# Residual convolution, layer normalisation, graph attention and expert-gated MLP

A Trainium2 kernel in raw Bass, and a series of changes to it. Each change is traced through the code, then its result is given.

The first block normalises and quantises sixteen images, convolves them with a residual add, normalises again and projects tokens into node rows, while the edges are sorted in the same loops. PE accumulates in the PSUM tensors `A` and `C` of four banks each, ACT and DVE evacuate them, and the sync queue streams images through the pairs `X`, `Q` and `D`. The second block gathers node rows by edge into `gath`, forms attention weights, scatters sums into `acc` and runs the expert MLP beside it. The third block multiplies the MLP results by the gates and adds the saved residual. Each engine runs its own stream, ordered by semaphore counts; on DVE, `L` also waits for each instruction it wraps.

## The inputs

The reference program's inputs, by name, type and shape:

~~~text
x: float32 [16, 64, 56, 56]
L0_conv_weight: float32 [64, 64, 3, 3]
L0_conv_bias: float32 [64]
L0_ffn_W_gat: float32 [64, 16]
L0_ffn_att_src: float32 [4, 4]
L0_ffn_att_dst: float32 [4, 4]
L0_ffn_b_gat: float32 [16]
L0_ffn_ln_gamma: float32 [16]
L0_ffn_ln_beta: float32 [16]
L0_ffn_W1: float32 [4, 64, 128]
L0_ffn_b1: float32 [4, 128]
L0_ffn_W2: float32 [4, 128, 64]
L0_ffn_b2: float32 [4, 64]
L0_ffn_edge_index: int32 [2, 262144]
~~~

## The kernel

This version passes the check below. Parts that the changes do not touch are left out, as marked.

~~~python
from contextlib import ExitStack, contextmanager
import concourse.bass as bass
from concourse import mybir
F32 = mybir.dt.float32
BF16 = mybir.dt.bfloat16
I32 = mybir.dt.int32
U32 = mybir.dt.uint32
U16 = mybir.dt.uint16
ALU = mybir.AluOpType
ACT = mybir.ActivationFunctionType
AX = mybir.AxisListType
P = 128
B, CH, HGT, WID = 16, 64, 56, 56
HALF_ROWS = HGT // 2
HALF = HALF_ROWS * WID
CHUNKS = 4
CHUNK = HALF // CHUNKS
CHUNK_ROWS = HALF_ROWS // CHUNKS
TAPS = 9
M = B * HGT * WID
TOK = 112
TOK_TILES = HALF // TOK
GROUP = 36
FLAT = B * CH * HGT * WID
GROUPS_P = -(-FLAT // (GROUP * P))
QCHUNKS = 17
QGROUPS = GROUPS_P // QCHUNKS
FLAT_P = GROUPS_P * GROUP
assert QCHUNKS * QGROUPS == GROUPS_P
MAGIC = 1.5 * 2.0 ** 23
TINY = 2.0 ** -100
EXP_BITS = 0x7F800000
INV_BITS = 0x7F000000
EDGES = 262144
ECOLS = EDGES // P
HEADS, DIM = 4, 4
FEAT = HEADS * DIM
ROW = FEAT + 2 * HEADS
VALS = FEAT + HEADS
BLK = 1024
BLK_BITS, LO_BITS = 10, 7
HI = BLK // P
NB = M // BLK
NQ = M // P
SORT_TILES = 64
SG = ECOLS // SORT_TILES
STEP = 32
RUN = 4
RUN_BITS = 2
FIELDS = 4
RUN_COLS = -(-((P * SORT_TILES + NB * (RUN - 1)) // RUN) // P)
SLOT_COLS = RUN_COLS * RUN
U = 4
UNIT_RUN_BITS = 7
UG = 4
G = UG * U
BUFS = 2
UNROLL = 4
MAX_UNITS = (EDGES + SG * NB * (RUN - 1) + NB * (U * P - RUN)) // (U * P)
NG = -(-MAX_UNITS // (UG * UNROLL)) * UNROLL
TILES = NG * G
ID_W = -(-NG * UG // P)
PLACES = TILES // RUN
ALL_PLACES = PLACES + SG * RUN_COLS
assert 1 << RUN_BITS == RUN and 1 << UNIT_RUN_BITS == U * P // RUN == P
BLKS = NB + 1
EXPERTS, HID = 4, 128
GQ = 8
PAIR_Q = 2 * HGT * WID // P
class Signal:
    def __init__(self, sem):
        self.sem, self.base, self.k = sem, 0, 0
    @property
    def value(self):
        return self.base + self.k
def link(eng, instr, sig):
    instr.then_inc(sig.sem, 1)
    sig.k += 1
    eng.wait_ge(sig.sem, sig.value)
def hold(eng, sem, value, turns):
    eng.wait_ge(sem, value)
    eng.sem_inc(turns, 1)
@contextmanager
def rolled(eng, start, stop, sig, per_trip):
    first = sig.value
    with eng.Fori(start, stop) as i:
        sig.base, sig.k = (i - start) * per_trip + first, 0
        yield i
        assert sig.k == per_trip, sig.k
    sig.base, sig.k = first + (stop - start) * per_trip, 0
def build(nc, x, conv_w, conv_b, w_gat, att_src, att_dst, b_gat, ln_g, ln_b, w1, b1, w2, b2, edges, out):
    ctx = ExitStack()
    with ctx:
        def sb(name, shape, dt=F32):
            return ctx.enter_context(nc.sbuf_tensor(name, shape, dt))
        def sems(names):
            return {n: ctx.enter_context(nc.semaphore(n)) for n in names.split()}
        def dram(name, shape, dt=F32):
            return nc.dram_tensor(name, shape, dt).ap()
# ... lines 100 to 130 left out
        A = ctx.enter_context(nc.psum_tensor("A", [P, 4, 512], F32))
        C = ctx.enter_context(nc.psum_tensor("C", [P, 4, 512], F32))
        with ExitStack() as ph:
            def tb(name, shape, dt=F32):
                return ph.enter_context(nc.sbuf_tensor(name, shape, dt))
# ... lines 136 to 141 left out
            X, D = [], []
# ... lines 143 to 145 left out
            S = tb("S", [P, CHUNKS, CHUNK])
            Q = [tb(f"Q{k}", [P, HALF_ROWS + 2, WID + 2], BF16) for k in range(2)]
# ... lines 148 to 150 left out
            QN = QGROUPS * GROUP
            F = [X[k].rearrange("p c n -> p (c n)")[:, 0:QN].rearrange("p (g e) -> p g e", e=GROUP) for k in range(2)]
# ... lines 153 to 201 left out
            sent = [ctx.enter_context(nc.semaphore(f"sent{k}")) for k in range(2)]
            block = ph.enter_context(nc.Block())
            def pixels(t, b, h):
                return t.rearrange("b c (s r) w -> b s c (r w)", s=2)[b, h]
# ... lines 206 to 210 left out
            WEIGHT_LOADS = 2 + 2 + 2 + 2 + 3 + 2 + 1 + 1 + 2
            @block.sync
            def _(sp):
# ... lines 214 to 228 left out
                for k in range(2):
                    sp.dma_start(b2s[k * CH:(k + 1) * CH, :], b2.rearrange("(j k) c -> k c j", k=2)[k], allow_slow_non_contiguous=True).then_inc(s["weights_loaded"], 16)
                sp.wait_ge(s["const_ready"], 1)
                sp.dma_start(xn_d[FLAT:P * FLAT_P].rearrange("(k n) -> k n", k=1), zero_row[0:1, 0:P * FLAT_P - FLAT]).then_inc(s["xn_pad"], 16)
                def load_x(b, k):
                    for h in range(2):
                        sp.dma_start(X[k][h * CH:(h + 1) * CH].rearrange("p c n -> p (c n)"), pixels(x, b, h)).then_inc(s[f"x_loaded{k}"], 16)
                def store_normed(i, k, more):
                    hold(sp, s["normed"], i * 2 + k + 1, s["sp_turns"])
                    for h in range(2):
# ... lines 239 to 252 left out
                def load_f(j, k):
                    sp.dma_start(F[k], xn_flat[:, j]).then_inc(s[f"f_loaded{k}"], 16)
                def store_q(i, k, more):
                    hold(sp, s["quantised"], i * 2 + k + 1, s["sp_turns"])
                    sp.dma_start(xq_flat[:, i * 2 + k], Fq[k]).then_inc(s[f"q_stored{k}"], 16)
                    if more:
                        load_f(i * 2 + k + 2, k)
# ... lines 260 to 266 left out
                for k in range(2):
                    sp.wait_ge(s[f"q_stored{k}"], (QCHUNKS + 1 - k) // 2 * 16)
                def load_c(b, k):
                    for h in range(2):
                        r = 0 if h == 0 else HALF_ROWS - 1
                        sp.dma_start(Q[k][h * CH:(h + 1) * CH, 1 - h:1 - h + HALF_ROWS + 1, 1:WID + 1],
                                     xq_img[b, :, r:r + HALF_ROWS + 1, :]).then_inc(s[f"c_loaded{k}"], 16)
                        sp.dma_start(X[k][h * CH:(h + 1) * CH].rearrange("p c n -> p (c n)"), pixels(x, b, h)).then_inc(s[f"c_loaded{k}"], 16)
                def store_rows(b):
                    hold(sp, s["rows_ready"], b + 1, s["sp_turns"])
                    for h in range(2):
                        sp.dma_start(node_img[b, h], rows[:, :, h * ROW:(h + 1) * ROW]).then_inc(s["rows_stored"], 16)
                def store_pair(i, more):
                    for k in range(2):
                        b = i * 2 + k
                        hold(sp, s["summed"], b + 1, s["sp_turns"])
                        sp.dma_start(x1_d[bass.ds(b * CHUNKS, CHUNKS)].rearrange("c p n -> p c n"), X[k]).then_inc(s[f"x1_stored{k}"], 16)
                        if not (isinstance(b, int) and b == 0):
                            store_rows(b - 1)
                        hold(sp, s["tokens_ready"], b + 1, s["sp_turns"])
                        sp.dma_start(t_d[bass.ds(b * CHUNKS, CHUNKS)].rearrange("c p n -> p c n"), D[k]).then_inc(s[f"t_stored{k}"], 16)
                        if more:
                            hold(sp, s[f"x1_stored{k}"], i * 16 + 16, s["sp_turns"])
                            load_c(b + 2, k)
                for k in range(2):
                    load_c(k, k)
                store_pair(0, True)
                with sp.Fori(1, B // 2 - 1) as i:
                    store_pair(i, True)
                store_pair(B // 2 - 1, False)
                store_rows(B - 1)
                for k in range(2):
                    sp.wait_ge(s[f"x1_stored{k}"], B // 2 * 16)
                    sp.wait_ge(s[f"t_stored{k}"], B // 2 * 16)
                sp.wait_ge(s["rows_stored"], B * 32)
                sp.wait_ge(s["blk_stored"], 16)
            @block.gpsimd
            def _(pool):
# ... lines 305 to 352 left out
                for k in range(2):
                    pool.wait_ge(sent[k], SG // 2 * RUN_COLS * 16)
            def mean_of(pe, src_t, done):
                for c in range(CHUNKS):
                    mm = pe.matmul(A[:, c, 0:CHUNK], halves[:], src_t[:, c, :], start=True, stop=True)
                mm.then_inc(done, 1)
            VAR_AT = 512 - 2 * TOK_TILES
            def variance_of(pe, k, done):
                squares = S[:].rearrange("p c n -> p (c n)")
                for j in range(TOK_TILES):
                    mm = pe.matmul(C[0:TOK, k, VAR_AT + j * 2:VAR_AT + (j + 1) * 2], squares[:, j * TOK:(j + 1) * TOK],
                                   halves[:].rearrange("p (h c) -> p h c", h=2)[:, :, 0], start=True, stop=True)
                mm.then_inc(done, 1)
            def spread_rstd(pe, done):
                for j in range(TOK_TILES):
                    for h in range(2):
                        mm = pe.matmul(A[h * CH:(h + 1) * CH, j // 4, (j % 4) * TOK:(j % 4 + 1) * TOK],
                                       rstd[:, j, h:h + 1].broadcast_to([TOK, CH]), ident[0:TOK, 0:TOK], start=True, stop=True)
                mm.then_inc(done, 1)
            @block.tensor
            def _(pe):
# ... lines 374 to 376 left out
                for k in range(4):
                    pe.matmul(A[:, k, 0:n], below[:], flat_count[:, k * n:(k + 1) * n], start=True, stop=True)
                    mm = pe.matmul(C[:, k, 0:n], ones[:], flat_count[:, k * n:(k + 1) * n], start=True, stop=True)
                mm.then_inc(s["prefix_ready"], 1)
                pe.wait_ge(s["w_blocks"], 1)
                for t in range(TAPS):
                    mm = pe.transpose(C[:].bitcast(BF16)[:, t // 4, (t % 4) * P:(t % 4 + 1) * P], cw_bd[:, t, :], ident_h[:])
                mm.then_inc(s["w_turned"], 1)
                pe.wait_ge(s["w_ready"], 1)
                def sort_step(g, k, j):
                    if j == 0 and not (isinstance(g, int) and g < 2):
                        pe.wait_ge(s["group_out"], g - 1)
                    pe.wait_ge(s["spread_steps"], g * 2 + j + 1)
                    fields = wide_rec[:, j].rearrange("p v c t -> p (v c) t")
                    for t in range(STEP):
                        mm = pe.matmul(C[:, k, 0:FIELDS * SLOT_COLS], hot_lo[:, j, :, t], fields[:, :, t],
                                       start=(j == 0 and t == 0), stop=(j == 1 and t == STEP - 1))
                    mm.then_inc(s["step_sums"], 1)
                def norm_pair(i):
                    for k in range(2):
                        b = i * 2 + k
                        if not (isinstance(b, int) and b == 0):
                            pe.wait_ge(s["normed"], b)
                        pe.wait_ge(s[f"x_loaded{k}"], i * 32 + 32)
                        mean_of(pe, X[k], s["mean_ready"])
                        pe.wait_ge(s["squared"], b + 1)
                        variance_of(pe, k, s["var_ready"])
                        pe.wait_ge(s["rstd_ready"], b + 1)
                        spread_rstd(pe, s["rstd_spread"])
                norm_pair(0)
                with pe.Fori(1, B // 2) as i:
                    norm_pair(i)
                for k in range(2):
# ... lines 410 to 415 left out
                def convolve(i, k):
                    pe.wait_ge(s[f"c_loaded{k}"], i * 64 + 64)
                    for c in range(CHUNKS):
                        for t in range(TAPS):
                            r0 = c * CHUNK_ROWS + t // 3
                            mm = pe.matmul(A[:, c, 0:CHUNK], cw_t[:, t, :], Q[k][:, r0:r0 + CHUNK_ROWS, t % 3:t % 3 + WID],
                                           start=(t == 0), stop=(t == TAPS - 1))
                    mm.then_inc(s["conv_done"], 1)
                def project(b, k):
                    if not (isinstance(b, int) and b == 0):
                        pe.wait_ge(s["rows_ready"], b)
                    tokens = D[k].rearrange("p c n -> p (c n)")
                    for j in range(TOK_TILES):
                        mm = pe.matmul(C[0:TOK, 2 + j // 7, (j % 7) * 2 * ROW:(j % 7 + 1) * 2 * ROW],
                                       tokens[:, j * TOK:(j + 1) * TOK], proj[:].rearrange("p s f -> p (s f)"), start=True, stop=True)
                    mm.then_inc(s["projected"], 1)
                def image_pair(i, last=False):
                    for k in range(2):
                        b, g = i * 2 + k, i * 2 + k + SG // 2
                        pe.wait_ge(s["summed"], b + 1)
                        mean_of(pe, X[k], s["mean2_ready"])
                        if not (isinstance(b, int) and b == 0):
                            project(b - 1, 1 - k)
                        pe.wait_ge(s["squared2"], b + 1)
                        variance_of(pe, 1 - k, s["var2_ready"])
                        sort_step(g, k, 0)
                        pe.wait_ge(s["rstd2_ready"], b + 1)
                        spread_rstd(pe, s["rstd2_spread"])
                        pe.wait_ge(s["tokens_ready"], b + 1)
                        if not (last and k == 1):
                            convolve(i + k, 1 - k)
                        sort_step(g, k, 1)
# ... lines 448 to 454 left out
            def _(act):
                act.wait_ge(s["const_ready"], 1)
                act.wait_ge(s["blocks_ready"], 1)
                act.dma_start(blk_d.rearrange("(p k) -> p k", p=P), unit_blk_i[:]).then_inc(s["blk_stored"], 16)
                def group_out(i, k):
                    act.wait_ge(s["step_sums"], i * 4 + k * 2 + 2)
                    if not (isinstance(i, int) and i == 0):
                        act.wait_ge(sent[k], i * (RUN_COLS * 16))
                    act.copy(run_slots[:, k].rearrange("p c v -> p v c"),
                             C[:, k, 0:FIELDS * SLOT_COLS].rearrange("p (v c) -> p v c", v=FIELDS)).then_inc(s["group_out"], 1)
                def deviations(eps, k, ready):
                    act.activation(dev[:].rearrange("p j h -> p (j h)"), C[0:TOK, k, VAR_AT:VAR_AT + 2 * TOK_TILES], ACT.Sqrt, bias=eps[0:TOK]).then_inc(ready, 1)
                with act.Fori(0, B // 2) as i:
                    for k in range(2):
                        act.wait_ge(s["centred"], i * 2 + k + 1)
                        act.activation(S[:], D[k], ACT.Square).then_inc(s["squared"], 1)
                        act.wait_ge(s["var_ready"], i * 2 + k + 1)
                        deviations(eps_c, k, s["deviated"])
                for k in range(2):
                    group_out(0, k)
                with act.Fori(1, SG // 4) as i:
                    for k in range(2):
                        group_out(i, k)
                def rows_out(b):
                    act.wait_ge(s["projected"], b + 1)
                    if not (isinstance(b, int) and b == 0):
                        act.wait_ge(s["rows_stored"], b * 32)
                    act.copy(rows[:].rearrange("p (k j) f -> p k (j f)", k=2), C[0:TOK, 2:4, 0:14 * ROW]).then_inc(s["rows_ready"], 1)
                def image_pair(i):
                    for k in range(2):
                        b = i * 2 + k
                        act.wait_ge(s["centred2"], b + 1)
                        act.activation(S[:], D[k], ACT.Square).then_inc(s["squared2"], 1)
                        if not (isinstance(b, int) and b == 0):
                            rows_out(b - 1)
                        act.wait_ge(s["var2_ready"], b + 1)
                        deviations(eps_t, 1 - k, s["deviated2"])
                        group_out(i + SG // 4, k)
                image_pair(0)
                with act.Fori(1, B // 2) as i:
                    image_pair(i)
                rows_out(B - 1)
            @block.vector
            def _(dve):
                step = Signal(s["vstep"])
                def L(instr):
                    link(dve, instr, step)
                dve.wait_ge(s["edges_loaded"], 32)
                field_i = run[:].bitcast(I32)
                L(dve.tensor_scalar(field_i, dst[:], BLK_BITS, None, ALU.arith_shift_right))
                L(dve.tensor_copy(blk_h[:], field_i))
                for b in range(NB):
                    L(dve.tensor_scalar(mask_h[:], blk_h[:], float(b), None, ALU.is_equal))
                    L(dve.tensor_reduce(count[:, b, :], mask_h[:].rearrange("p (g t) -> p g t", g=SG), AX.X, ALU.add))
                dve.engine_nop().then_inc(s["counted"], 1)
                by_step = field_i.rearrange("p (n t) -> p n t", t=STEP)
                L(dve.tensor_scalar(field_i, src[:], 8, None, ALU.arith_shift_right))
                L(dve.tensor_copy(rec[:, :, 0, :], by_step))
                L(dve.tensor_scalar(field_i, src[:], 255, None, ALU.bitwise_and))
                L(dve.tensor_copy(rec[:, :, 1, :], by_step))
# ... lines 515 to 519 left out
                def banks(t):
                    return t.rearrange("p (k n) -> p k n", k=4)
# ... lines 522 to 571 left out
                    def over(v, n):
                        return v.rearrange("p (k t) -> p k t", k=1).broadcast_to([P, n, STEP])
# ... lines 574 to 592 left out
                SORT_LINKS = 2 * 2 + 6
                def quantise(vals, whole, quant, n):
                    def wide(v):
                        return v.rearrange("p (n k) -> p n k", k=1).broadcast_to([P, n, GROUP])
# ... lines 597 to 631 left out
                def norm_pair(i):
                    for k in range(2):
                        b = i * 2 + k
                        dve.wait_ge(s["mean_ready"], b + 1)
                        if not (isinstance(i, int) and i == 0):
                            dve.wait_ge(s[f"xn_stored{k}"], i * 32)
                        dve.tensor_tensor(D[k], X[k], A[:, :, 0:CHUNK], ALU.subtract).then_inc(s["centred"], 1)
                        rank(b * per_image)
                        dve.wait_ge(s["deviated"], b + 1)
                        dve.reciprocal(rstd[:], dev[:]).then_inc(s["rstd_ready"], 1)
                        rank(b * per_image + 1)
                        dve.wait_ge(s["rstd_spread"], b + 1)
                        scale(D[k], s["normed"])
                        for r in range(2, per_image):
                            rank(b * per_image + r)
# ... lines 647 to 674 left out
                def image_pair(i):
                    for k in range(2):
                        b = i * 2 + k
                        one_hot_step(i + SG // 4, k, 0)
                        dve.wait_ge(s["conv_done"], b + 1)
                        dve.scalar_tensor_tensor(out=X[k], in0=A[:, :, 0:CHUNK], scalar=cbias[:], in1=X[k],
                                                 op0=ALU.add, op1=ALU.add).then_inc(s["summed"], 1)
                        spread_step(i + SG // 4, k, 0)
                        dve.wait_ge(s["mean2_ready"], b + 1)
                        if not (isinstance(i, int) and i == 0):
                            dve.wait_ge(s[f"t_stored{k}"], i * 16)
                        dve.tensor_tensor(D[k], X[k], A[:, :, 0:CHUNK], ALU.subtract).then_inc(s["centred2"], 1)
                        group_places(i + SG // 4, k)
                        dve.wait_ge(s["deviated2"], b + 1)
                        dve.reciprocal(rstd[:], dev[:]).then_inc(s["rstd2_ready"], 1)
                        one_hot_step(i + SG // 4, k, 1)
                        spread_step(i + SG // 4, k, 1)
                        dve.wait_ge(s["rstd2_spread"], b + 1)
                        scale(D[k], s["tokens_ready"])
# ... lines 694 to 696 left out
        with ExitStack() as ph:
            def tb(name, shape, dt=F32):
                return ph.enter_context(nc.sbuf_tensor(name, shape, dt))
# ... lines 700 to 717 left out
            adst = tb("adst", [P, G, HEADS])
            shift = tb("shift", [P, G, HEADS])
            logit = tb("logit", [P, G, HEADS])
            weight = tb("weight", [P, G, HEADS])
            vals = tb("vals", [P, G, VALS])
            spread = tb("spread", [P, G, HI, VALS])
            gate_rows = tb("gate_rows", [GQ * 3 * EXPERTS, 4, P], BF16)
            T = tb("T", [P, CHUNK])
            hid = tb("hid", [P, CHUNK])
            mlp = tb("mlp", [P, 2, 2, CHUNK])
            s = sems(
                "nodes_loaded sorted_loaded src_ready vstep2 amax_rows amax_turned amax_diag amax_spread self_logits self_weights "
                "lo_hot_ready dst_rows_ready turned turned_copied picked_ready picked_read logits_ready weights_ready rows_used "
                "spread_ready scattered places_ready pool_turns2 sp_turns2 act_turns2 "
                "t_loaded0 t_loaded1 t_used0 t_used1 hidden gelu_ready pair_done pair_out "
                "squares_ready sqvar_ready sqrt_ready exp_in exp_ready gates_split gates_turned gates_copied gates_stored"
            )
            mlp_stored = [ctx.enter_context(nc.semaphore(f"mlp_stored{h}")) for h in range(2)]
            gathered = [ctx.enter_context(nc.semaphore(f"gathered{k}")) for k in range(BUFS)]
            gate_stored = [ctx.enter_context(nc.semaphore(f"gate_stored{k}")) for k in range(4)]
            block = ph.enter_context(nc.Block())
            parts = nodes[:].rearrange("p q f -> p (q f)")[:, 0:NQ * 3 * EXPERTS // 2].bitcast(BF16).rearrange("p (q e) -> p q e", e=3 * EXPERTS)
            def over_nodes(v, n):
                return v.rearrange("p (k f) -> p k f", k=1).broadcast_to([P, NQ, n])
            def bank_of(u):
                return 1 + u // 2, u % 2 * HI * VALS
            def unit_blocks(eng, g):
                return nc.values_load_multi_w_load_instructions(
                    blk_row[0:1, bass.ds(g * UG, UG)], engines=[eng.engine], min_val=0, max_val=NQ - HI,
                    skip_runtime_bounds_check_because="the blocks are clamped to the last one where they are made")[1]
            MLP_CHUNKS = B * CHUNKS
            MLP_TRIPS = MLP_CHUNKS * 2 // UNROLL
            TRIPS = NG // UNROLL
            assert MLP_TRIPS < TRIPS
            @block.sync
            def _(sp):
                sp.dma_start(srt[:].rearrange("p c k -> p (c k)"), edge_d.rearrange("(p n) e -> p (n e)", p=P)[:, 0:TILES * FIELDS]).then_inc(s["sorted_loaded"], 16)
                sp.dma_start(blk_row[:], blk_d.rearrange("(k n) -> k n", k=1)).then_inc(s["sorted_loaded"], 16)
                for k in range(4):
                    n = NQ // 4
                    sp.dma_start(nodes[:, k * n:(k + 1) * n, :], node_d.rearrange("(q l) f -> l q f", l=P)[:, k * n:(k + 1) * n, :]).then_inc(s["nodes_loaded"], 16)
                for h in range(2):
                    sp.dma_start(T[h * CH:(h + 1) * CH], t_d[0, h * CH:(h + 1) * CH]).then_inc(s[f"t_loaded{h}"], 16)
                with sp.Fori(1, MLP_CHUNKS) as m:
                    for h in range(2):
                        hold(sp, s[f"t_used{h}"], m, s["sp_turns2"])
                        sp.dma_start(T[h * CH:(h + 1) * CH], t_d[m, h * CH:(h + 1) * CH]).then_inc(s[f"t_loaded{h}"], 16)
                for k in range(NQ // GQ):
                    sp.wait_ge(s["gates_copied"], k + 1)
                    sp.dma_start(gate_d[k].rearrange("q e l -> (q e) l"), gate_rows[:, k % 4, :]).then_inc(gate_stored[k % 4], 16)
                for k in range(4):
                    sp.wait_ge(gate_stored[k], 16 * len(range(k, NQ // GQ, 4)))
            @block.gpsimd
            def _(pool):
                step = Signal(s["places_ready"])
                pool.wait_ge(s["src_ready"], 1)
                def gather(i, k):
                    if not (isinstance(i, int) and i == 0):
                        pool.wait_ge(s["rows_used"], (i - 1) * BUFS + k + 1)
                    link(pool, pool.tensor_copy(places[:, k, :].bitcast(I32), src_no[:, bass.ds((i * BUFS + k) * G, G)]), step)
                    pool.sem_inc(s["pool_turns2"], 1)
                    for j in range(G):
                        pool.indirect_dma_start(gath[:, k, j, :], None, node_d,
                                                bass.IndirectOffsetOnAxis(ap=places[:, k, j:j + 1], axis=0)).then_inc(gathered[k], 16)
                for k in range(BUFS):
                    gather(0, k)
                with rolled(pool, 1, NG // BUFS, step, BUFS) as i:
                    for k in range(BUFS):
                        gather(i, k)
            @block.scalar
            def _(act):
# ... lines 789 to 797 left out
                def weigh(g):
                    act.wait_ge(s["logits_ready"], g + 1)
                    act.activation(weight[:], logit[:], ACT.Exp).then_inc(s["weights_ready"], 1)
                def gelu(m, h, e):
                    v = (m * 2 + h) * EXPERTS + e
                    act.wait_ge(s["hidden"], v + 1)
                    act.activation(hid[:], A[:, 2, 0:CHUNK], ACT.Gelu, bias=b1s[:, e:e + 1]).then_inc(s["gelu_ready"], 1)
                def pair_out(m, h, j):
                    if j == 0 and not (isinstance(m, int) and m == 0):
                        act.wait_ge(mlp_stored[h], m * 16)
                    act.wait_ge(s["pair_done"], (m * 2 + h) * 2 + j + 1)
                    act.activation(mlp[:, h, j, :], A[:, 3, 0:CHUNK], ACT.Identity, bias=b2s[:, j:j + 1]).then_inc(s["pair_out"], 1)
                    if j == 1:
                        act.wait_ge(s["pair_out"], (m * 2 + h) * 2 + 2)
# ... lines 812 to 870 left out
            def _(pe):
# ... lines 872 to 959 left out
                for k in range(NQ // GQ):
                    if k == 0:
                        pe.wait_ge(s["gates_split"], 1)
                    if k >= 4:
                        pe.wait_ge(s["gates_copied"], k - 3)
                    pe.transpose(A[0:GQ * 3 * EXPERTS, k % 4, 0:P // 2].bitcast(BF16), parts[:, k * GQ:(k + 1) * GQ, :].rearrange("p q e -> p (q e)"), ident_h[:]).then_inc(s["gates_turned"], 1)
            @block.vector
            def _(dve):
                step = Signal(s["vstep2"])
                def L(instr):
                    link(dve, instr, step)
                dve.wait_ge(s["sorted_loaded"], 32)
                dve.scalar_tensor_tensor(out=src_no[:], in0=srt[:, :, 0], scalar=256.0, in1=srt[:, :, 1], op0=ALU.mult, op1=ALU.add).then_inc(s["src_ready"], 1)
                dve.wait_ge(s["nodes_loaded"], 64)
                a_src, a_dst = nodes[:, :, FEAT:FEAT + HEADS], nodes[:, :, FEAT + HEADS:ROW]
                dve.tensor_reduce(amax[:], a_src.rearrange("p q f -> p f q"), AX.X, ALU.max).then_inc(s["amax_rows"], 1)
                dve.wait_ge(s["amax_turned"], 1)
                L(dve.tensor_reduce(amax_t[:], C[0:HEADS, 1, 0:P], AX.X, ALU.max))
                dve.tensor_scalar(amax_d[:], ident[0:HEADS, 0:HEADS], amax_t[:], None, ALU.mult).then_inc(s["amax_diag"], 1)
                dve.wait_ge(s["amax_spread"], 1)
                L(dve.tensor_copy(amax[:], A[:, 3, 0:HEADS]))
                def leaky(out_t, v):
                    return dve.scalar_tensor_tensor(out=out_t, in0=v, scalar=0.2, in1=v, op0=ALU.mult, op1=ALU.max)
# ... lines 983 to 988 left out
                L(dve.tensor_copy(acc[:, :, FEAT:VALS], nb[:]))
                for h in range(HEADS):
                    L(dve.tensor_tensor(acc[:, :, h * DIM:(h + 1) * DIM], nodes[:, :, h * DIM:(h + 1) * DIM],
                                        nb[:, :, h:h + 1].broadcast_to([P, NQ, DIM]), ALU.mult))
                def per_edge(v):
                    return v.rearrange("p (k f) -> p k f", k=1).broadcast_to([P, G, HEADS])
                def one_hots(g, k):
                    L(dve.tensor_tensor(hi_hot[:, k], lane[:, 1:HI + 1].rearrange("p (k h) -> p k h", k=1).broadcast_to([P, G, HI]),
                                        hi[:, bass.ds(g * G, G)].rearrange("p (t k) -> p t k", k=1).broadcast_to([P, G, HI]), ALU.is_equal))
                    dve.tensor_tensor(lo_hot[:, k], lane[:].rearrange("p (k h) -> p k h", k=1).broadcast_to([P, G, P]),
                                      lo[:, bass.ds(g * G, G)].rearrange("p (t k) -> p t k", k=1).broadcast_to([P, G, P]),
                                      ALU.is_equal).then_inc(s["lo_hot_ready"], 1)
                def logits(g, i, k):
                    dve.wait_ge(s["picked_ready"], g * 2 + 2)
                    dve.tensor_tensor(picked[:], C[:, 0, 0:G * HI * HEADS].rearrange("p (t h f) -> p t f h", t=G, h=HI),
                                      hi_hot[:, k].rearrange("p t (k h) -> p t k h", k=1).broadcast_to([P, G, HEADS, HI]),
                                      ALU.mult).then_inc(s["picked_read"], 1)
                    dve.wait_ge(s["picked_read"], g + 1)
                    L(dve.tensor_reduce(adst[:], picked[:], AX.X, ALU.add))
                    L(dve.tensor_tensor(shift[:], adst[:], per_edge(amax[:]), ALU.add))
                    L(leaky(shift[:], shift[:]))
                    dve.wait_ge(gathered[k % BUFS], (i * (UNROLL // BUFS) + k // BUFS + 1) * (G * 16))
                    L(dve.tensor_tensor(adst[:], adst[:], gath[:, k % BUFS, :, FEAT:FEAT + HEADS], ALU.add))
                    L(leaky(adst[:], adst[:]))
                    dve.tensor_tensor(logit[:], adst[:], shift[:], ALU.subtract).then_inc(s["logits_ready"], 1)
                def add_up(g):
                    qs = unit_blocks(dve, g)
                    for u in range(UG):
                        bank, at = bank_of(u)
                        if u % 2 == 0:
                            dve.wait_ge(s["scattered"], g * 2 + bank)
                        here = acc[:, bass.ds(qs[u], HI), :]
                        L(dve.tensor_tensor(here, here, C[:, bank, at:at + HI * VALS].rearrange("p (h v) -> p h v", h=HI), ALU.add))
                def spread_out(g, k):
# ... lines 1023 to 1029 left out
                    dve.tensor_tensor(spread[:], hi_hot[:, k].rearrange("p t (h k) -> p t h k", k=1).broadcast_to([P, G, HI, VALS]),
                                      vals[:].rearrange("p t (k v) -> p t k v", k=1).broadcast_to([P, G, HI, VALS]),
                                      ALU.mult).then_inc(s["spread_ready"], 1)
                def body(i, k, last=False):
                    g = i * UNROLL + k
                    left = UNROLL - 1 - k if last else UNROLL
                    spread_out(g, k)
                    if left >= 2:
                        one_hots(g + 2, (k + 2) % UNROLL)
                    if left >= 1:
                        logits(g + 1, i + (k + 1) // UNROLL, (k + 1) % UNROLL)
                    add_up(g)
                one_hots(0, 0)
                one_hots(1, 1)
                logits(0, 0, 0)
                with rolled(dve, 0, TRIPS - 1, step, UNROLL * (5 + UG + 2)) as i:
                    for k in range(UNROLL):
                        body(i, k)
                for k in range(UNROLL):
                    body(TRIPS - 1, k, True)
# ... lines 1050 to 1058 left out
                L(dve.tensor_scalar(na[:, :, 1], na[:, :, 0], 1.0 / FEAT, None, ALU.mult))
                dve.tensor_tensor(dev, dev, na[:, :, 1:2].broadcast_to([P, NQ, FEAT]), ALU.subtract).then_inc(s["squares_ready"], 1)
                dve.wait_ge(s["sqvar_ready"], 1)
                dve.tensor_reduce(na[:, :, 0], agg, AX.X, ALU.add).then_inc(s["squares_ready"], 1)
                dve.wait_ge(s["sqrt_ready"], 1)
                L(dve.reciprocal(na[:, :, 2], na[:, :, 1]))
# ... lines 1065 to 1079 left out
                L(dve.tensor_reduce(top, na[:], AX.X, ALU.max))
                dve.tensor_tensor(nb[:], na[:], acc[:, :, EXPERTS:EXPERTS + 1].broadcast_to([P, NQ, EXPERTS]), ALU.subtract).then_inc(s["exp_in"], 1)
                dve.wait_ge(s["exp_ready"], 1)
                L(dve.tensor_scalar(rank, rank, 1.5, None, ALU.is_lt))
# ... lines 1084 to 1090 left out
                        L(dve.tensor_copy(part, nb[:]))
                        L(dve.tensor_tensor(nb[:], nb[:], part, ALU.subtract))
                    else:
                        dve.tensor_copy(part, nb[:]).then_inc(s["gates_split"], 1)
                for k in range(NQ // GQ):
                    dve.wait_ge(s["gates_turned"], k + 1)
                    if k >= 4:
                        dve.wait_ge(gate_stored[k % 4], 16 * (k // 4))
                    dve.tensor_copy(gate_rows[:, k % 4, :], A[0:GQ * 3 * EXPERTS, k % 4, 0:P // 2].bitcast(BF16)).then_inc(s["gates_copied"], 1)
        with ExitStack() as ph:
            def tb(name, shape, dt=F32):
                return ph.enter_context(nc.sbuf_tensor(name, shape, dt))
            gate_t = tb("gate_t", [3 * EXPERTS, 2, PAIR_Q, P], BF16)
            NBUF, AHEAD = 8, 6
            mlp = tb("mlp3", [P, NBUF, 2, 2, CHUNK])
# ... lines 1106 to 1108 left out
            chunk_in = [ctx.enter_context(nc.semaphore(f"chunk_in{k}")) for k in range(NBUF)]
            chunk_out = [ctx.enter_context(nc.semaphore(f"chunk_out{k}")) for k in range(NBUF)]
            block = ph.enter_context(nc.Block())
            ROUNDS = B // 4
            PER = 2 * CHUNKS
            STEPS = 2 * PER
            out_rows = out.rearrange("b c (s k r) w -> b k s c (r w)", s=2, k=CHUNKS)
            @block.sync
            def _(sp):
                def load(n, k):
                    sp.dma_start(mlp[:, k], mlp_d[n].rearrange("s p j n -> p s j n")).then_inc(chunk_in[k], 16)
                    sp.dma_start(X1[:, k], x1_d[n]).then_inc(chunk_in[k], 16)
                def load_gates(pair, half):
                    sp.dma_start(gate_t[:, half], gate_d.rearrange("k q e l -> e (k q) l")[:, bass.ds(pair * PAIR_Q, PAIR_Q), :]).then_inc(s[f"gate_loaded{half}"], 16)
                load_gates(0, 0)
                for k in range(AHEAD):
                    load(k, k)
                load_gates(1, 1)
                def store_and_load(r, t, more, first=False):
                    k, ahead = t % NBUF, (t + AHEAD) % NBUF
                    hold(sp, s["summed3"], r * STEPS + t + 1, s["sp_turns3"])
                    for h in range(2):
                        sp.dma_start(out_rows[r * 4 + t // CHUNKS, t % CHUNKS, h], X1[h * CH:(h + 1) * CH, k]).then_inc(chunk_out[k], 16)
                    if more or t < STEPS - AHEAD:
                        if not first or t >= NBUF - AHEAD:
                            hold(sp, chunk_out[ahead], (r * (STEPS // NBUF) + (t + AHEAD) // NBUF) * 32, s["sp_turns3"])
                        load(r * STEPS + t + AHEAD, ahead)
                    if more and t % PER == PER - 1:
                        load_gates(r * 2 + 2 + t // PER, t // PER)
                for t in range(STEPS):
                    store_and_load(0, t, True, True)
                with sp.Fori(1, ROUNDS - 1) as r:
                    for t in range(STEPS):
                        store_and_load(r, t, True)
                for t in range(STEPS):
                    store_and_load(ROUNDS - 1, t, False)
                for k in range(NBUF):
                    sp.wait_ge(chunk_out[k], ROUNDS * STEPS // NBUF * 32)
            @block.tensor
            def _(pe):
                def spread_gates(r, t, h, j, first):
                    w = (t * 2 + h) * 2 + j
                    n = (t % PER) // CHUNKS * HGT * WID + h * HALF + t % CHUNKS * CHUNK
                    if j == 0 and h == 0 and t % PER == 0:
                        pe.wait_ge(s[f"gate_loaded{t // PER}"], r * 16 + 16)
                    if w >= 4 or not first:
                        pe.wait_ge(s["gated_ready"], r * STEPS * 4 + w - 3)
                    pe.matmul(A[:, w % 4, 0:CHUNK], pick[:, 2 * j:2 * j + 2, :].rearrange("e k c -> e (k c)"),
                              gate_t[:, t // PER].rearrange("e q l -> e (q l)")[:, n:n + CHUNK], start=True, stop=True).then_inc(s["gate_ready"], 1)
                def fold_pair(r, t, h, j, first):
                    w = (t * 2 + h) * 2 + j
                    if h == 0 and j == 0 and (t >= 2 or not first):
                        pe.wait_ge(s["summed3"], r * STEPS + t - 1)
                    pe.wait_ge(s["gated_ready"], r * STEPS * 4 + w + 1)
                    pe.matmul(C[h * CH:(h + 1) * CH, t % 2, 0:CHUNK], fold[:], gated[:, w % 4, :],
                              start=(j == 0), stop=(j == 1)).then_inc(s["folded"], 1)
                def round_of(r, first):
                    todo = [(t, h, j) for t in range(STEPS) for h in range(2) for j in range(2)]
                    for w, at in enumerate(todo):
                        spread_gates(r, *at, first)
                        if w >= 2:
                            fold_pair(r, *todo[w - 2], first)
                    for at in todo[-2:]:
                        fold_pair(r, *at, first)
                round_of(0, True)
                with pe.Fori(1, ROUNDS) as r:
                    round_of(r, False)
            @block.vector
            def _(dve):
                def add_x1(r, t):
                    dve.wait_ge(s["folded"], (r * STEPS + t + 1) * 4)
                    dve.tensor_tensor(X1[:, t % NBUF], X1[:, t % NBUF], C[:, t % 2, 0:CHUNK], ALU.add).then_inc(s["summed3"], 1)
                def round_of(r, first):
                    for t in range(STEPS):
                        dve.wait_ge(chunk_in[t % NBUF], (r * (STEPS // NBUF) + t // NBUF + 1) * 32)
                        for h in range(2):
                            for j in range(2):
                                w = (t * 2 + h) * 2 + j
                                dve.wait_ge(s["gate_ready"], r * STEPS * 4 + w + 1)
                                if w >= 4 or not first:
                                    dve.wait_ge(s["folded"], r * STEPS * 4 + w - 3)
                                dve.tensor_tensor(gated[:, w % 4, :], mlp[:, t % NBUF, h, j, :], A[:, w % 4, 0:CHUNK], ALU.mult).then_inc(s["gated_ready"], 1)
                        if t:
                            add_x1(r, t - 1)
                    add_x1(r, STEPS - 1)
                round_of(0, True)
                with dve.Fori(1, ROUNDS) as r:
                    round_of(r, False)
_INS = ['x', 'L0_conv_weight', 'L0_conv_bias', 'L0_ffn_W_gat', 'L0_ffn_att_src', 'L0_ffn_att_dst', 'L0_ffn_b_gat',
        'L0_ffn_ln_gamma', 'L0_ffn_ln_beta', 'L0_ffn_W1', 'L0_ffn_b1', 'L0_ffn_W2', 'L0_ffn_b2', 'L0_ffn_edge_index']
def kernel(**inputs):
# ... lines 1200 to 1204 left out
    for name in _INS:
        a = _np.ascontiguousarray(inputs[name])
        arrays[f"in_{name}"] = a
        args.append(nc.dram_tensor(f"in_{name}", a.shape, mybir.dt.from_np(a.dtype), kind="ExternalInput").ap())
    args.append(nc.dram_tensor("out_0", (B, CH, HGT, WID), F32, kind="ExternalOutput").ap())
# ... lines 1210 to 1213 left out
~~~

## The check

Each version is built for the chip and then run in the instruction-level simulator with its race detector on. The run must end, and the outputs must be finite and agree with the reference within bounds. A version can fail by a data race (a PSUM bank conflict among them), a semaphore race, a deadlock, NaN or inf, wrong values, a read of memory that it has not written, or a refusal by the build. The simulator fills memory that was never written with NaN and refuses most reads of bytes that still belong to an earlier tile.

## Change 1, to the kernel above

~~~diff
--- before.py
+++ after.py
@@ -357,10 +357,10 @@
                     mm = pe.matmul(A[:, c, 0:CHUNK], halves[:], src_t[:, c, :], start=True, stop=True)
                 mm.then_inc(done, 1)
             VAR_AT = 512 - 2 * TOK_TILES
-            def variance_of(pe, k, done):
+            def variance_of(pe, done):
                 squares = S[:].rearrange("p c n -> p (c n)")
                 for j in range(TOK_TILES):
-                    mm = pe.matmul(C[0:TOK, k, VAR_AT + j * 2:VAR_AT + (j + 1) * 2], squares[:, j * TOK:(j + 1) * TOK],
+                    mm = pe.matmul(C[0:TOK, 3, VAR_AT + j * 2:VAR_AT + (j + 1) * 2], squares[:, j * TOK:(j + 1) * TOK],
                                    halves[:].rearrange("p (h c) -> p h c", h=2)[:, :, 0], start=True, stop=True)
                 mm.then_inc(done, 1)
             def spread_rstd(pe, done):
@@ -400,7 +400,7 @@
                         pe.wait_ge(s[f"x_loaded{k}"], i * 32 + 32)
                         mean_of(pe, X[k], s["mean_ready"])
                         pe.wait_ge(s["squared"], b + 1)
-                        variance_of(pe, k, s["var_ready"])
+                        variance_of(pe, s["var_ready"])
                         pe.wait_ge(s["rstd_ready"], b + 1)
                         spread_rstd(pe, s["rstd_spread"])
                 norm_pair(0)
@@ -437,7 +437,7 @@
                         if not (isinstance(b, int) and b == 0):
                             project(b - 1, 1 - k)
                         pe.wait_ge(s["squared2"], b + 1)
-                        variance_of(pe, 1 - k, s["var2_ready"])
+                        variance_of(pe, s["var2_ready"])
                         sort_step(g, k, 0)
                         pe.wait_ge(s["rstd2_ready"], b + 1)
                         spread_rstd(pe, s["rstd2_spread"])
@@ -462,14 +462,14 @@
                         act.wait_ge(sent[k], i * (RUN_COLS * 16))
                     act.copy(run_slots[:, k].rearrange("p c v -> p v c"),
                              C[:, k, 0:FIELDS * SLOT_COLS].rearrange("p (v c) -> p v c", v=FIELDS)).then_inc(s["group_out"], 1)
-                def deviations(eps, k, ready):
-                    act.activation(dev[:].rearrange("p j h -> p (j h)"), C[0:TOK, k, VAR_AT:VAR_AT + 2 * TOK_TILES], ACT.Sqrt, bias=eps[0:TOK]).then_inc(ready, 1)
+                def deviations(eps, ready):
+                    act.activation(dev[:].rearrange("p j h -> p (j h)"), C[0:TOK, 3, VAR_AT:VAR_AT + 2 * TOK_TILES], ACT.Sqrt, bias=eps[0:TOK]).then_inc(ready, 1)
                 with act.Fori(0, B // 2) as i:
                     for k in range(2):
                         act.wait_ge(s["centred"], i * 2 + k + 1)
                         act.activation(S[:], D[k], ACT.Square).then_inc(s["squared"], 1)
                         act.wait_ge(s["var_ready"], i * 2 + k + 1)
-                        deviations(eps_c, k, s["deviated"])
+                        deviations(eps_c, s["deviated"])
                 for k in range(2):
                     group_out(0, k)
                 with act.Fori(1, SG // 4) as i:
@@ -488,7 +488,7 @@
                         if not (isinstance(b, int) and b == 0):
                             rows_out(b - 1)
                         act.wait_ge(s["var2_ready"], b + 1)
-                        deviations(eps_t, 1 - k, s["deviated2"])
+                        deviations(eps_t, s["deviated2"])
                         group_out(i + SG // 4, k)
                 image_pair(0)
                 with act.Fori(1, B // 2) as i:
~~~

The change puts the variance sums of both image loops in bank 3 of `C`, where they previously went to bank `k` or `1 - k`, and drops that argument from `variance_of` and `deviations`. Two things are to be checked: whether `rows_out` has finished reading bank 3 before `variance_of` writes it, and whether `deviations` has finished reading bank 3 before `project` writes it.

In its turn for image `b`, ACT runs the `ACT.Square` activation that raises `squared2`, then `rows_out(b - 1)`, whose copy reads `C[0:TOK, 2:4, 0:14 * ROW]`, banks 2 and 3. PE runs `project(b - 1, 1 - k)`, waits for `squared2` at `b + 1` and enters `variance_of`, which now writes columns 484 to 511 of bank 3.

Take image 1. The second `squared2` increment comes from the activation in front of `rows_out(0)`, so the wait says nothing about that copy. The copy starts once `project(0, 0)` has raised `projected`, just as PE goes on to `variance_of`; PE's first wait for `rows_ready` is inside `project` for image 1, one turn later. Columns 0 to 335 and 484 to 511 are disjoint, but the Trainium skill's PSUM page says two engines collide on a shared bank and quadrant whatever the bytes, without arbitration.

At the second place, `deviations` raises `deviated2`, DVE's `reciprocal` follows it, and PE waits for `rstd2_ready` one turn before that image's `project`. This order holds. The unordered read and write of bank 3 at image 1 remain a data race.

Verdict: it fails with a data race.

Result: the version failed with a data race.

~~~text
PsumBankConflict: PSUM bank conflict (core 0): PE WRITE(C) and the earlier Activation READ(C) both use PSUM bank 7, partitions 0-31, and nothing orders them: the earlier instruction is Activation instruction #54 and engine PE is only synchronized with Activation instructions through #53. Two engines may not access one 2048-byte PSUM bank within the same 32-partition quadrant at the same time, reads included and whether or not their bytes overlap (here partitions 0-111 on Activation and 0-111 on PE): the bank is one single-ported RAM per partition and the hardware does not arbitrate. On trn2 the NEFF runs to completion and NRT reports TRAINIUM_NC_ERROR_TYPE_PSUM_COLLISION (NRT_EXEC_COMPLETED_WITH_ERR, code 1004), a colliding read can return corrupted data and a colliding Activation or DVE write is mostly dropped; measured for every pairing of a PE write, an Activation read or write and a DVE read or write in one block, clean across quadrants and across banks. Order the two with a semaphore wait, or put them on different banks. (neuron-cc's scheduler fences such pairs, in a pass concourse does not run; Tile serializes the accesses to each PSUM bank.)
[cut]
~~~

## Change 2, to the kernel above

This one passes the check and is taken as given; later changes start from it.

~~~diff
--- before.py
+++ after.py
@@ -54,7 +54,7 @@
 UNIT_RUN_BITS = 7
 UG = 4
 G = UG * U
-BUFS = 2
+BUFS = 4
 UNROLL = 4
 MAX_UNITS = (EDGES + SG * NB * (RUN - 1) + NB * (U * P - RUN)) // (U * P)
 NG = -(-MAX_UNITS // (UG * UNROLL)) * UNROLL
@@ -66,6 +66,7 @@
 BLKS = NB + 1
 EXPERTS, HID = 4, 128
 GQ = 8
+GATE_BUFS = 8
 PAIR_Q = 2 * HGT * WID // P
 class Signal:
     def __init__(self, sem):
@@ -721,7 +722,7 @@
             weight = tb("weight", [P, G, HEADS])
             vals = tb("vals", [P, G, VALS])
             spread = tb("spread", [P, G, HI, VALS])
-            gate_rows = tb("gate_rows", [GQ * 3 * EXPERTS, 4, P], BF16)
+            gate_rows = tb("gate_rows", [GQ * 3 * EXPERTS, GATE_BUFS, P], BF16)
             T = tb("T", [P, CHUNK])
             hid = tb("hid", [P, CHUNK])
             mlp = tb("mlp", [P, 2, 2, CHUNK])
@@ -734,7 +735,7 @@
             )
             mlp_stored = [ctx.enter_context(nc.semaphore(f"mlp_stored{h}")) for h in range(2)]
             gathered = [ctx.enter_context(nc.semaphore(f"gathered{k}")) for k in range(BUFS)]
-            gate_stored = [ctx.enter_context(nc.semaphore(f"gate_stored{k}")) for k in range(4)]
+            gate_stored = [ctx.enter_context(nc.semaphore(f"gate_stored{k}")) for k in range(GATE_BUFS)]
             block = ph.enter_context(nc.Block())
             parts = nodes[:].rearrange("p q f -> p (q f)")[:, 0:NQ * 3 * EXPERTS // 2].bitcast(BF16).rearrange("p (q e) -> p q e", e=3 * EXPERTS)
             def over_nodes(v, n):
@@ -764,9 +765,9 @@
                         sp.dma_start(T[h * CH:(h + 1) * CH], t_d[m, h * CH:(h + 1) * CH]).then_inc(s[f"t_loaded{h}"], 16)
                 for k in range(NQ // GQ):
                     sp.wait_ge(s["gates_copied"], k + 1)
-                    sp.dma_start(gate_d[k].rearrange("q e l -> (q e) l"), gate_rows[:, k % 4, :]).then_inc(gate_stored[k % 4], 16)
-                for k in range(4):
-                    sp.wait_ge(gate_stored[k], 16 * len(range(k, NQ // GQ, 4)))
+                    sp.dma_start(gate_d[k].rearrange("q e l -> (q e) l"), gate_rows[:, k % GATE_BUFS, :]).then_inc(gate_stored[k % GATE_BUFS], 16)
+                for k in range(GATE_BUFS):
+                    sp.wait_ge(gate_stored[k], 16 * len(range(k, NQ // GQ, GATE_BUFS)))
             @block.gpsimd
             def _(pool):
                 step = Signal(s["places_ready"])
@@ -970,6 +971,14 @@
                     link(dve, instr, step)
                 dve.wait_ge(s["sorted_loaded"], 32)
                 dve.scalar_tensor_tensor(out=src_no[:], in0=srt[:, :, 0], scalar=256.0, in1=srt[:, :, 1], op0=ALU.mult, op1=ALU.add).then_inc(s["src_ready"], 1)
+                def one_hots(g, k):
+                    L(dve.tensor_tensor(hi_hot[:, k], lane[:, 1:HI + 1].rearrange("p (k h) -> p k h", k=1).broadcast_to([P, G, HI]),
+                                        hi[:, bass.ds(g * G, G)].rearrange("p (t k) -> p t k", k=1).broadcast_to([P, G, HI]), ALU.is_equal))
+                    dve.tensor_tensor(lo_hot[:, k], lane[:].rearrange("p (k h) -> p k h", k=1).broadcast_to([P, G, P]),
+                                      lo[:, bass.ds(g * G, G)].rearrange("p (t k) -> p t k", k=1).broadcast_to([P, G, P]),
+                                      ALU.is_equal).then_inc(s["lo_hot_ready"], 1)
+                one_hots(0, 0)
+                one_hots(1, 1)
                 dve.wait_ge(s["nodes_loaded"], 64)
                 a_src, a_dst = nodes[:, :, FEAT:FEAT + HEADS], nodes[:, :, FEAT + HEADS:ROW]
                 dve.tensor_reduce(amax[:], a_src.rearrange("p q f -> p f q"), AX.X, ALU.max).then_inc(s["amax_rows"], 1)
@@ -992,12 +1001,6 @@
                                         nb[:, :, h:h + 1].broadcast_to([P, NQ, DIM]), ALU.mult))
                 def per_edge(v):
                     return v.rearrange("p (k f) -> p k f", k=1).broadcast_to([P, G, HEADS])
-                def one_hots(g, k):
-                    L(dve.tensor_tensor(hi_hot[:, k], lane[:, 1:HI + 1].rearrange("p (k h) -> p k h", k=1).broadcast_to([P, G, HI]),
-                                        hi[:, bass.ds(g * G, G)].rearrange("p (t k) -> p t k", k=1).broadcast_to([P, G, HI]), ALU.is_equal))
-                    dve.tensor_tensor(lo_hot[:, k], lane[:].rearrange("p (k h) -> p k h", k=1).broadcast_to([P, G, P]),
-                                      lo[:, bass.ds(g * G, G)].rearrange("p (t k) -> p t k", k=1).broadcast_to([P, G, P]),
-                                      ALU.is_equal).then_inc(s["lo_hot_ready"], 1)
                 def logits(g, i, k):
                     dve.wait_ge(s["picked_ready"], g * 2 + 2)
                     dve.tensor_tensor(picked[:], C[:, 0, 0:G * HI * HEADS].rearrange("p (t h f) -> p t f h", t=G, h=HI),
@@ -1039,8 +1042,6 @@
                     if left >= 1:
                         logits(g + 1, i + (k + 1) // UNROLL, (k + 1) % UNROLL)
                     add_up(g)
-                one_hots(0, 0)
-                one_hots(1, 1)
                 logits(0, 0, 0)
                 with rolled(dve, 0, TRIPS - 1, step, UNROLL * (5 + UG + 2)) as i:
                     for k in range(UNROLL):
@@ -1094,9 +1095,9 @@
                         dve.tensor_copy(part, nb[:]).then_inc(s["gates_split"], 1)
                 for k in range(NQ // GQ):
                     dve.wait_ge(s["gates_turned"], k + 1)
-                    if k >= 4:
-                        dve.wait_ge(gate_stored[k % 4], 16 * (k // 4))
-                    dve.tensor_copy(gate_rows[:, k % 4, :], A[0:GQ * 3 * EXPERTS, k % 4, 0:P // 2].bitcast(BF16)).then_inc(s["gates_copied"], 1)
+                    if k >= GATE_BUFS:
+                        dve.wait_ge(gate_stored[k % GATE_BUFS], 16 * (k // GATE_BUFS))
+                    dve.tensor_copy(gate_rows[:, k % GATE_BUFS, :], A[0:GQ * 3 * EXPERTS, k % 4, 0:P // 2].bitcast(BF16)).then_inc(s["gates_copied"], 1)
         with ExitStack() as ph:
             def tb(name, shape, dt=F32):
                 return ph.enter_context(nc.sbuf_tensor(name, shape, dt))
~~~

## Change 3, on top of change 2

~~~diff
--- before.py
+++ after.py
@@ -504,9 +504,12 @@
                 field_i = run[:].bitcast(I32)
                 L(dve.tensor_scalar(field_i, dst[:], BLK_BITS, None, ALU.arith_shift_right))
                 L(dve.tensor_copy(blk_h[:], field_i))
+                by_group = mask_h[:].rearrange("p (g t) -> p g t", g=SG)
                 for b in range(NB):
                     L(dve.tensor_scalar(mask_h[:], blk_h[:], float(b), None, ALU.is_equal))
-                    L(dve.tensor_reduce(count[:, b, :], mask_h[:].rearrange("p (g t) -> p g t", g=SG), AX.X, ALU.add))
+                    for n in (SORT_TILES // 2, SORT_TILES // 4):
+                        L(dve.tensor_tensor(by_group[:, :, 0:n], by_group[:, :, 0:n], by_group[:, :, n:2 * n], ALU.add))
+                    L(dve.tensor_reduce(count[:, b, :], by_group[:, :, 0:SORT_TILES // 4], AX.X, ALU.add))
                 dve.engine_nop().then_inc(s["counted"], 1)
                 by_step = field_i.rearrange("p (n t) -> p n t", t=STEP)
                 L(dve.tensor_scalar(field_i, src[:], 8, None, ALU.arith_shift_right))
@@ -1001,6 +1004,12 @@
                                         nb[:, :, h:h + 1].broadcast_to([P, NQ, DIM]), ALU.mult))
                 def per_edge(v):
                     return v.rearrange("p (k f) -> p k f", k=1).broadcast_to([P, G, HEADS])
+                def one_hots(g, k):
+                    L(dve.tensor_tensor(hi_hot[:, k], lane[:, 1:HI + 1].rearrange("p (k h) -> p k h", k=1).broadcast_to([P, G, HI]),
+                                        hi[:, bass.ds(g * G, G)].rearrange("p (t k) -> p t k", k=1).broadcast_to([P, G, HI]), ALU.is_equal))
+                    dve.tensor_tensor(lo_hot[:, k], lane[:].rearrange("p (k h) -> p k h", k=1).broadcast_to([P, G, P]),
+                                      lo[:, bass.ds(g * G, G)].rearrange("p (t k) -> p t k", k=1).broadcast_to([P, G, P]),
+                                      ALU.is_equal).then_inc(s["lo_hot_ready"], 1)
                 def logits(g, i, k):
                     dve.wait_ge(s["picked_ready"], g * 2 + 2)
                     dve.tensor_tensor(picked[:], C[:, 0, 0:G * HI * HEADS].rearrange("p (t h f) -> p t f h", t=G, h=HI),
~~~

The change folds `mask_h` in place with two additions per block before the reduction into `count`, and defines `one_hots` a second time ahead of `logits`. Two things are to be checked: whether the folds leave each group's exact total in the columns that `tensor_reduce` reads, and whether calls after the second definition write the same `hi_hot` and `lo_hot` slots with the same semaphore counts.

`by_group` views the 2048 columns of `mask_h` as `SG` = 32 groups of 64. With `n` = 32, columns 0 to 31 receive the sum of `t` and `t + 32`; with `n` = 16, columns 0 to 15 receive the sum of four entries, `t`, `t + 16`, `t + 32` and `t + 48`. `tensor_reduce` reads columns `0:SORT_TILES // 4`, which is 0 to 15, so all 64 entries count once.

The output coincides exactly with `in0` and is disjoint from `in1`. Entries are 0 or 1, so a folded value is at most 4 and a total at most 64, exact in bf16 and fp32 alike. Each instruction goes through `L`, and `link` waits for its increment before the next is issued. The `is_equal` of the next block rewrites all of `mask_h`.

The second `one_hots` repeats the text of the first, with the same `L`, slots and `lo_hot_ready` increment. `one_hots(0, 0)` and `one_hots(1, 1)` have run by then; `body` looks the name up when called and gets the second. Each call still gives one `L` step and one `lo_hot_ready`, so the `rolled` total of 44 per trip stands.

Verdict: it passes the check.

Result: the version passed the check.

## Change 4, on top of change 2

~~~diff
--- before.py
+++ after.py
@@ -54,7 +54,7 @@
 UNIT_RUN_BITS = 7
 UG = 4
 G = UG * U
-BUFS = 4
+BUFS = 2
 UNROLL = 4
 MAX_UNITS = (EDGES + SG * NB * (RUN - 1) + NB * (U * P - RUN)) // (U * P)
 NG = -(-MAX_UNITS // (UG * UNROLL)) * UNROLL
@@ -504,9 +504,12 @@
                 field_i = run[:].bitcast(I32)
                 L(dve.tensor_scalar(field_i, dst[:], BLK_BITS, None, ALU.arith_shift_right))
                 L(dve.tensor_copy(blk_h[:], field_i))
+                by_group = mask_h[:].rearrange("p (g t) -> p g t", g=SG)
                 for b in range(NB):
                     L(dve.tensor_scalar(mask_h[:], blk_h[:], float(b), None, ALU.is_equal))
-                    L(dve.tensor_reduce(count[:, b, :], mask_h[:].rearrange("p (g t) -> p g t", g=SG), AX.X, ALU.add))
+                    for n in (SORT_TILES // 2, SORT_TILES // 4):
+                        L(dve.tensor_tensor(by_group[:, :, 0:n], by_group[:, :, 0:n], by_group[:, :, n:2 * n], ALU.add))
+                    L(dve.tensor_reduce(count[:, b, :], by_group[:, :, 0:SORT_TILES // 4], AX.X, ALU.add))
                 dve.engine_nop().then_inc(s["counted"], 1)
                 by_step = field_i.rearrange("p (n t) -> p n t", t=STEP)
                 L(dve.tensor_scalar(field_i, src[:], 8, None, ALU.arith_shift_right))
~~~

The change returns `BUFS` to two and folds `mask_h` in place with two additions per block before the reduction into `count`. Two things are to be checked: whether the `gathered` and `rows_used` thresholds, which depend on `BUFS`, name the right fill of each `gath` slot, and whether each fold of `mask_h` is complete and exact before the next instruction reads it.

With `BUFS` = 2, `gather(i, k)` fills slot `k` with group `2i + k` by 16 indirect transfers of 16 increments, 256 per fill. From `i` = 1 on it first waits for `rows_used` at `(i - 1) * 2 + k + 1`, the one-based number of the group that held the slot on the previous trip.

`logits` handles group `4i + k` in slot `k % 2` and waits for `(i * 2 + k // 2 + 1) * 256`. Group `4i + k` is fill `2i + k // 2` of its slot, counted from zero, so the threshold is that fill's end. `NG` is 144: each slot gets 72 fills, and the last group waits for 72 × 256. Two links per trip meet `rolled`'s `BUFS`.

`mask_h` holds 32 groups of 64 zeros and ones. The folds with `n` = 32 and `n` = 16 leave four-entry sums in columns 0 to 15, the ones `tensor_reduce` reads; values up to 4 are exact. Output and `in0` coincide, and `in1` is disjoint. The Trainium skill's VectorE page says a same-engine read after a write needs a semaphore, and every `L` supplies that wait, so each fold is complete before it is read.

Verdict: it passes the check.

Result: the version passed the check.
